# A change to a kernel

A Trainium2 kernel in raw Bass. Each change is traced through the code before it is run; then its result is given, and at the end why.

## The inputs

From the reference program:

~~~python
kernel_name = 'mk_gnn_resnorm_d4_gnn_r16_3f6014'
~~~

The reference program's inputs, by name, type and shape:

~~~text
x: float32 [1875, 256]
src: int32 [60000]
dst: int32 [60000]
edge_type_2: int32 [60000]
edge_type_8: int32 [60000]
L0_gnn_conv_weights: float32 [8, 4, 256, 64]
L0_gnn_attn_l: float32 [8, 4, 64]
L0_gnn_attn_r: float32 [8, 4, 64]
L0_gnn_h_bias: float32 [256]
L1_gnn_W_rel: float32 [2, 256, 256]
L1_gnn_b_rel: float32 [2, 256]
L1_gnn_W_ih: float32 [1024, 256]
L1_gnn_b_ih: float32 [1024]
L1_gnn_b_hh: float32 [1024]
L1_gnn_W1: float32 [128, 256]
L1_gnn_b1: float32 [128]
L1_gnn_W2: float32 [128, 128]
L1_gnn_b2: float32 [128]
L1_gnn_W3: float32 [256, 128]
L1_gnn_b3: float32 [256]
L2_gnn_W_proj1: float32 [256, 256]
L2_gnn_b_proj1: float32 [256]
L2_gnn_W_l1: float32 [256, 256]
L2_gnn_b_l1: float32 [256]
L2_gnn_W_r1: float32 [256, 256]
L2_gnn_W_proj2: float32 [256, 256]
L2_gnn_b_proj2: float32 [256]
L2_gnn_W_l2: float32 [256, 256]
L2_gnn_b_l2: float32 [256]
L2_gnn_W_r2: float32 [256, 256]
L3_gnn_weight: float32 [256, 256]
L3_gnn_attn_l: float32 [4, 64]
L3_gnn_attn_r: float32 [4, 64]
~~~

## The kernel

This version passes the check below. Parts that the changes do not touch are left out, as marked.

~~~python
import concourse.bass as bass
from concourse import mybir
from contextlib import ExitStack
F32 = mybir.dt.float32
F16 = mybir.dt.float16
BF16 = mybir.dt.bfloat16
I32 = mybir.dt.int32
SP, DVE, PE = mybir.EngineType.SP, mybir.EngineType.DVE, mybir.EngineType.PE
U16 = mybir.dt.uint16
ALU = mybir.AluOpType
ACT = mybir.ActivationFunctionType
AX = mybir.AxisListType
N = 1875
E = 60000
D = 256
P = 128
NT = -(-N // P)
NP = NT * P
NLAST = N - (NT - 1) * P
H = 4
HD = D // H
R8 = 8
R2 = 2
GR = 4
EP = GR * P * P
TILES = -(-E // P)
WIN = 16
WINS = -(-N // WIN)
NW = WINS * WIN
STEPS = E // P + WINS
SH = NT
KW = WIN * SH
PAD_DST = 2047
BIG = 1e30
EPS = 1e-5
Q = 4 * P
FW = D + H
PG = 4
NG = P // PG
OPG = PG // 2 + 1
AU = 32
AS = 8
A_N = (STEPS - AS) // AU
TABS_AT = 10
NFS = 8
SC = -(-STEPS // P)
SFULL = SC - 1
GTAIL = -(-(STEPS - SFULL * P) // PG)
KOW = PG * SC * P
assert SFULL * P <= 512 and PG * P <= 512 and PG * SC * 3 * H <= 512
GB = 7
NGB = TILES // GB
assert NGB * GB == TILES and NGB % 2 == 1
BATCH = 16 * GB
NSLOT = 3
GC_ER, GC_ET, GC_LOOP = 10, 2, 62
LINE = 4
RSTEPS = E // P + NT
RB = 4
RK, PACK = 4, 4096
OPACK = 2 ** 15
assert STEPS % 2 == 0 and AU % 2 == 0 and KW * WINS < OPACK
RBLK = -(-TILES // RB)
RRING = 32
NRB = RRING // RB
RG = 8
RGRP = -(-RSTEPS // RG)
RB8 = 8
ORING = 3
assert NT <= RRING - RB and RRING % RB == 0 and RG == 2 * RB
GROUPS = [(t, min(t + 4, NT)) for t in range(0, NT, 4)]
CW = NW // 4
CN = 3 * P
NC = NP // CN
STRIDE = -(-STEPS // LINE) * LINE
A_SLO, A_KEY, A_DJ, A_IDX, A_WS, A_WI, A_IOT = (STRIDE * i for i in range(7))
A_SEL = 7 * STRIDE
A_F = A_SEL + GR * STEPS
A_SUM = A_F + 4 * Q
A_DG = A_SUM + H * STEPS
A_BIG = A_DG + Q
A_W0 = A_BIG
A_XT0 = A_W0 + 2 * R8 * D
A_FS = A_XT0 + 2 * NP
A_IE = A_DG
A_RING = A_BIG
A_KO = A_RING + 2 * GB * FW
A_OHT = A_KO + 2048
A_ERW = A_OHT + 2048
A_ERS = A_ERW + WINS * 3 * H // 2
A_OH = A_OHT
A_SK = A_OH + AS * (P // 2 + KW)
A_EV = A_ERS
A_ET = A_KO
A_SELT = A_ET + 2 * 4 * P
A_S = A_RING + 4096
A_BA = A_S + H * Q
A_FA = A_ERS
A_CIN, A_CRF, A_CRB = A_SLO, A_WS, A_WS + Q
A_FL = A_DJ
A_NF, A_NL, A_NB = A_SEL + GB * FW, A_F, A_ERS + P * SC * H
assert A_S >= A_RING + 2 * GB * FW
G_EARLY = GR - 1
B_EARLY = -(-G_EARLY * P // GB)
A_OR = 2 * NP
A_TB = A_F + Q
A_DJR = A_F + 3 * Q
A_AL = A_SUM
A_HB = A_AL + H * Q
assert A_SK + 2 * AU <= A_ERS and GB * FW <= GR * STEPS
assert A_TB % LINE == 0 and A_OR + ORING * RG * P <= A_TB and RSTEPS <= Q
A_X = 0
A_XT = A_X + 2 * NP
A_B1 = A_XT + 2 * NP
A_B2 = A_B1 + NT * (D + 2 * H)
A_CH = A_B2 + 2 * NP
A_WT = A_CH + 2 * NW
A_REM = A_WT + 12 * D
A_BI = A_REM + D
A_END = A_BI + 4 * D
MW = 3 * D // 2
A_CNT = A_B1 + NT * MW
A_FB = A_WT - RRING * FW
assert A_FB >= A_HB + D and A_OR >= A_X + NT * D
assert A_CNT + NW <= A_CH and A_B1 + R2 * NT * MW <= A_WT and A_B1 + 12 * CN <= A_CNT
SPAN = (2048 + 1 - (P - 1)) // P - 1
assert A_FS + NFS * 2 * FW <= A_END and A_BA + H * Q <= A_FA and A_FA + H * Q <= A_NB and A_NB + Q <= A_END and A_NF + Q <= A_NL and A_CRB + Q <= A_X + (NT - 1) * D and A_CIN + 2 * Q <= A_FL and A_FL + 2 * Q <= A_WS and A_ERS + P * SC * H <= A_END and A_KO + 3 * KOW // 2 <= A_ERW
def build(nc, rec, x, xT, edge0, w0, a0l, a0r, cols, hrow, wrel, brow, wih, w1, w2, w3, b3, wp1, bp1, wl1, bl1, wr1, wp2, bp2, wl2, bl2, wr2,
          wt3, a3l, a3r, out):
    ctx = ExitStack()
    with ctx:
        sb = lambda n, s, d: ctx.enter_context(nc.sbuf_tensor(n, s, d))
        sem = lambda n: ctx.enter_context(nc.semaphore(n))
        feat_t = nc.dram_tensor("feat_table", (NP * R8, FW), F32).ap()
        rows_t = nc.dram_tensor("edge_rows", (P, TILES * FW), F32).ap()
        er_t = nc.dram_tensor("er_table", (NP * R8, H), F32).ap()
        xt_t = nc.dram_tensor("xt_table", (NP, D + 2 * H), F32).ap()
        sorted_t = nc.dram_tensor("sorted_records", (EP, 4), I32).ap()
        al_t = nc.dram_tensor("al_table", (NP, H), F32).ap()
        AR = sb("arena", [P, A_END], F32)
        ADJ = sb("adjacency", [P, R2, NW * SH], U16)
# ... lines 142 to 151 left out
        GI = sb("gather_idx", [P, 2, GB], I32)
        TCOL = sb("step_tile", [P, SC], F32)
        BC = sb("bias_cols", [P, 32], F32)
        ST = sb("ln_stats", [P, NT, 6], F32)
        MV = sb("ln_mean_var", [P, NT, 2], F32)
        RS = sb("ln_rstd", [P, NT], F32)
        RC = sb("recip_count", [P, NT], F32)
# ... lines 159 to 161 left out
        SCOL = sb("step_times_128", [P, SC], F32)
        NXT = sb("next_tile", [P, GR, 4], I32)
        FLG = sb("unsorted_flag", [P, 1], I32)
        FLF = sb("unsorted_count", [P, 3], F32)
        RD = sb("lane_ends", [P, 2, GR * H], F32)
        BANKS = ctx.enter_context(nc.psum_tensor("bank", [P, 8 * 512], F32))
        PS = [BANKS[:, 512 * i:512 * (i + 1)] for i in range(8)]
        def ar(off, *dims, dt=None):
            n = 1
            for d in dims:
                n *= d
            v = AR[:, off:off + n]
            if len(dims) == 2:
                v = v.rearrange("p (a b) -> p a b", b=dims[1])
            elif len(dims) == 3:
                v = v.rearrange("p (a b c) -> p a b c", b=dims[1], c=dims[2])
            return v
        EARLY = ADJ[:, :, :].rearrange("p r k -> p (r k)").bitcast(F32)
        RL = EARLY[:, 0:4 * Q].bitcast(I32)
        RLv = RL.rearrange("p (n f) -> p n f", f=4)
        LI = EARLY[:, 4 * Q:5 * Q].bitcast(I32)
        LJ = EARLY[:, 5 * Q:6 * Q].bitcast(I32)
        IDm = EARLY[:, 7 * Q:8 * Q]
        AT = EARLY[:, 8 * Q:8 * Q + 4 * Q * 2].rearrange("p (a n) -> p a n", a=2)
        TMP = EARLY[:, 16 * Q:20 * Q]
        VL = EARLY[:, 20 * Q:20 * Q + 128].rearrange("p (k n) -> p k n", k=2)
        ELS = EARLY[:, 21 * Q:21 * Q + NT * 64].rearrange("p (t n) -> p t n", n=64)
        SB0 = 24 * Q
        DT = EARLY[:, SB0:SB0 + Q]
        DLO, DHI = EARLY[:, SB0 + Q:SB0 + 2 * Q], EARLY[:, SB0 + 2 * Q:SB0 + 3 * Q]
        RT = EARLY[:, SB0 + 3 * Q:SB0 + 7 * Q].bitcast(I32)
        LD = EARLY[:, SB0 + 7 * Q:SB0 + 8 * Q]
# ... lines 194 to 196 left out
        CUR = EARLY[:, SB0 + 10 * Q + 16:SB0 + 10 * Q + 32]
        TOT = EARLY[:, SB0 + 10 * Q + 32:SB0 + 10 * Q + 48]
        RNK = EARLY[:, SB0 + 10 * Q + 48:SB0 + 10 * Q + 52]
        POS = EARLY[:, SB0 + 10 * Q + 52:SB0 + 10 * Q + 53].bitcast(I32)
        RS4 = EARLY[:, SB0 + 10 * Q + 56:SB0 + 10 * Q + 60].bitcast(I32)
        NTL = GR * P
        CMR = EARLY[:, SB0:SB0 + Q].bitcast(F16)[:, 0:RSTEPS]
        WSR = EARLY[:, SB0 + Q:SB0 + Q + RSTEPS]
        IDR = EARLY[:, SB0 + 2 * Q:SB0 + 2 * Q + RSTEPS]
        IDI = EARLY[:, SB0 + 3 * Q:SB0 + 3 * Q + RSTEPS].bitcast(I32)
        SELR = EARLY[:, 53 * Q:53 * Q + GR * RSTEPS // 2].bitcast(F16).rearrange("p (g s) -> p g s", g=GR)
        SEL16 = EARLY[:, 50 * Q:50 * Q + GR * STEPS // 2].bitcast(F16).rearrange("p (g s) -> p g s", g=GR)
        FL16 = EARLY[:, SB0 + 4 * Q:SB0 + 4 * Q + 3 * Q // 2].bitcast(F16).rearrange("p (f n) -> p f n", f=3)
        SLO, KEY, DJ, IDX, WS, IOT = (ar(o, STEPS) for o in (A_SLO, A_KEY, A_DJ, A_IDX, A_WS, A_IOT))
        OFF = ar(A_WI, STEPS // 2).bitcast(I32)
        WSI = ar(A_WS, STEPS).bitcast(I32)
        WSI2 = WSI.rearrange("p (n k) -> p n k", k=2)
        SEL = ar(A_SEL, GR, STEPS)
        Fl = ar(A_F, 4, Q)
        DST = Fl[:, 2, :].rearrange("p (g e) -> p g e", g=GR)
        SUM = ar(A_SUM, Q, H)
        AL = ar(A_AL, Q, H)
        DJR = ar(A_DJR, RSTEPS)
        RTAB = ar(A_TB, RSTEPS).bitcast(I32)
        HB = ar(A_HB, D)
        OHR = ar(A_OR, ORING, RG * P)
        DG = EARLY[:, 43 * Q:44 * Q]
        LKEY = EARLY[:, 44 * Q:44 * Q + GR * (P + 1)].rearrange("p (g e) -> p g e", g=GR)
        KEY16 = EARLY[:, 47 * Q:47 * Q + SC * P // 2].bitcast(F16).rearrange("p (c e) -> p c e", e=P)
        OFFP = EARLY[:, 45 * Q + 8:45 * Q + 8 + P * SC].bitcast(I32)
        ERF = EARLY[:, 48 * Q:48 * Q + WINS * H].rearrange("p (w h) -> p w h", h=H)
        ERG = EARLY[:, 49 * Q:49 * Q + WINS * H].rearrange("p (w h) -> p w h", h=H)
        OHS = [AR[:, A_OH + k * (P // 2 + KW):A_OH + k * (P // 2 + KW) + P // 2].bitcast(F16) for k in range(AS)]
        OHK = [AR[:, A_OH + k * (P // 2 + KW) + P // 2:A_OH + (k + 1) * (P // 2 + KW)].bitcast(F16) for k in range(AS)]
        EV = [AR[:, A_EV + k * KW:A_EV + (k + 1) * KW].bitcast(U16).rearrange("p (r k) -> p r k", r=R2) for k in range(AS)]
        W0 = ar(A_W0, 2, R8 * D)
        XT0 = ar(A_XT0, 2, NP)
        FS = ar(A_FS, NFS, 2 * FW).rearrange("p k (r d) -> p k r d", d=FW)
        IE = ar(A_IE, Q).bitcast(I32)
        SLOT = [ar(o, GB, FW) for o in (A_RING, A_RING + GB * FW, A_SEL)]
        KO = [AR[:, A_KO + k * KOW // 2:A_KO + (k + 1) * KOW // 2].bitcast(F16) for k in range(3)]
        ERW = AR[:, A_ERW:A_ERS].bitcast(BF16)
        ERWv = ERW.rearrange("p (w q h) -> p w q h", q=3, h=H)
        ERS, ERSf = AR[:, A_ERS:A_ERS + P * SC * H].rearrange("p (a c h) -> p a c h", c=SC, h=H), ar(A_ERS, P * SC * H)
        ET, SELT = ar(A_ET, 2, 4 * P), ar(A_SELT, 2, 4 * P)
        S, FA, BA = ar(A_S, H, Q), ar(A_FA, H, Q), ar(A_BA, H, Q)
        FL = ar(A_FL, 2, Q)
        NF, NL, NB, CRF, CRB = (ar(o, Q)[0:H, :] for o in (A_NF, A_NL, A_NB, A_CRF, A_CRB))
        CIF, CIB = (ar(A_CIN + Q * j, Q)[0:H, :] for j in range(2))
        UNR = EARLY[0:H, 43 * Q:44 * Q]
        FB, FBf = ar(A_FB, RRING, FW), ar(A_FB, RRING * FW)
        SK = ar(A_SK, 2, AU)
        SLO_KEY = ar(A_SLO, 2, STRIDE)
        X, XT = ar(A_X, NT, D), ar(A_XT, 2, NP)
        B1, B2 = ar(A_B1, NT, D), ar(A_B2, NT, D)
        MT = [AR[:, A_B1 + MW * i:A_B1 + MW * (i + 1)] for i in range(R2 * NT)]
        CNTS = ar(A_CNT, NW)
        def parts(i):
            return [MT[i].bitcast(BF16)[:, D * q:D * (q + 1)] for q in range(3)]
        WIDE = [AR[:, A_B1 + D * i:A_B1 + D * (i + 1)] for i in range(R2 * NT)]
        def chunk(at, k, wide):
            if wide:
                return AR[:, at[1] + k * NW:at[1] + (k + 1) * NW]
            return AR[:, at[0] + k * NW // 2:at[0] + (k + 1) * NW // 2].bitcast(F16)
        REM = ar(A_REM, D)
        CH1, CH2 = (A_XT + 2 * NP - NW, A_B1 + R2 * NT * D), (A_CH, A_CH)
        CNTX = ar(A_XT, NW)
# ... lines 264 to 268 left out
        CH = ar(A_CH, 2, NW)
        HC = [ar(A_WT + 1024 + k * 2 * CN, 2, CN) for k in range(2)]
        WREL = ar(A_WT, 2 * R2, D).rearrange("p (k r) n -> p k r n", k=2)
        WIH = ar(A_WT + 1024, 2, 3 * D)
# ... lines 273 to 277 left out
        BROW = ar(A_BI, 4 * D)
        BPF = AR[:, A_BI:A_BI + 2 * D].bitcast(BF16)
        BP = BPF.rearrange("p (b n) -> p b n", n=D)
        BHI, BMID, BLO = (AR[:, A_CH + 2 * D * j:A_CH + 2 * D * (j + 1)].bitcast(BF16) for j in range(3))
        BREM = ar(A_CH + 6 * D, 4 * D)
        GT = ar(A_B1, 6, CN)
        CC, HN, X1, X2 = ar(A_B1 + 6 * CN, 2, CN), ar(A_B1 + 8 * CN, 2, CN), ar(A_B1 + 10 * CN, CN), ar(A_B1 + 11 * CN, CN)
        names = """bias_ready turn_cols kb_mm ld_rec ld_w0 ld_xt ld_at ld_e3 consts fields idx_mm idx_ev vl_done tab_mm tab_ev tab_st feat_mm
            feat_ev diag_done bc_mm sel_free collected cmp_done ws_mm selr_ready djr_mm sel_ready fld_mm fld_ev steps_done a_oh a_mm a_ev a_add
            pool_link lane_mm lane_ev flags_in flags_mm tail_ready tail_mm cin_ready cin_mm exp_ready exp_done
            alpha_ready als_mm als_ev r_oh r_wgt r_mm ld_hb ld_x ld_bc ld_wt1 ht_ready ht_add
            var_ready std_ready ln_done xt_mm xt_eva xt_evd h_mm h_ev m_mm m_ev chunk_ready chunk_used agg_eva
# ... lines 290 to 295 left out
        g_done = [sem(f"scores_gathered{i}") for i in range(NSLOT)]
        row_dma = [sem(f"row_buffer_moved{i}") for i in range(NRB)]
        fs_all = [16 * len(range(k, 4 * NT, NFS)) for k in range(NFS)]
        g3 = [sem(f"rows_gathered{i}") for i in range(len(GROUPS))]
        r_st = [sem(f"rows_stored{i}") for i in range(NSLOT)]
        REL = S3.rearrange("p a b -> p (a b)")[0:1, 0:RBLK - NRB].bitcast(I32)
        def offsets(engine, step, n, most, table=OFF):
            return nc.values_load_multi_w_load_instructions(
                table[0:1, bass.ds(step, n)],
                engines=[engine], min_val=0, max_val=most,
                skip_runtime_bounds_check_because="window and tile numbers of the walk stay in range for any sorted edges")[1]
        def kc_total(n):
            return PG // 2 * n + min(n, GTAIL)
        block = ctx.enter_context(nc.Block())
        @block.sync
        def _(sp):
            sp.dma_start(RL.rearrange("p (g n) -> p g n", g=GR),
# ... lines 313 to 327 left out
            def store_scores():
                sp.wait_ge(s["tab_ev"], 2)
                sp.dma_start(er_t.rearrange("(t p r) h -> p t (r h)", p=P, r=R8), ELS[:, :, 32:64]).then_inc(s["er_st"], 16)
            for i in range(NT * 4):
                if i == 0:
                    store_scores()
                sp.wait_ge(s["feat_ev"], i + 1)
                sp.wait_ge(s["tab_st"], i + 1)
                c, k = i % 4, i % NFS
                sp.dma_start(ftr[i // 4, :, 2 * c:2 * c + 2, :], FS[:, k, :, :]).then_inc(row_dma[k], 16)
            rows_b = rows_t.rearrange("p (t d) -> p t d", d=FW)
            for b in range(NGB):
                k = b % NSLOT
                sp.wait_ge(g_done[k], BATCH * (b // NSLOT + 1))
                sp.dma_start(rows_b[:, GB * b:GB * (b + 1), :], SLOT[k]).then_inc(r_st[k], 16)
            for k in range(NSLOT):
                sp.wait_ge(r_st[k], 16 * ((NGB + NSLOT - 1 - k) // NSLOT))
            sp.dma_start(HB[0:1, :], hrow).then_inc(s["ld_hb"], 16)
            def first_weights():
                for r in range(R2):
                    sp.dma_start(WREL[:, :, r, :], wrel[r, :, :].rearrange("(k p) n -> p k n", k=2)).then_inc(s["ld_wt1"], 16)
                for i, b in enumerate((brow[0:1, :], brow[1:2, :], b3)):
                    sp.dma_start(BROW[0:3, D * i:D * (i + 1)], b.broadcast_to([3, D])).then_inc(s["ld_wt1"], 16)
            def load_x():
                sp.wait_ge(s["a_add"], STEPS + 1)
                sp.wait_ge(s["ht_ready"], 1)
                sp.dma_start(X[:, 0:NT - 1, :], x[0:(NT - 1) * P, :].rearrange("(t p) d -> p t d", p=P)).then_inc(s["ld_x"], 16)
                sp.dma_start(X[0:NLAST, NT - 1, :], x[(NT - 1) * P:N, :]).then_inc(s["ld_x"], 16)
            for b in range(RBLK):
                t0, t1 = RB * b, min(RB * (b + 1), TILES)
                if b == 0:
                    sp.wait_ge(s["collected"], NGB)
                if b == (A_S - A_FB) // (RB * FW):
                    sp.wait_ge(s["als_mm"], H)
                if b >= NRB:
# ... lines 363 to 400 left out
        def _(pool):
            g = nc.gpsimd
            g.memset(ident[:, :], 0.0).then_inc(s["pool_link"], 1)
            g.memset(ones[:, :], 1.0)
            g.memset(ones16[:, :], 1.0)
            pool.wait_ge(s["pool_link"], 1)
            g.affine_select(out=ident[:, :], in_=ident[:, :], compare_op=ALU.not_equal, fill=1.0, base=0,
                            pattern=[[-1, P]], channel_multiplier=1)
            g.memset(ident16[:, :], 0.0).then_inc(s["pool_link"], 1)
            pool.wait_ge(s["pool_link"], 2)
            g.affine_select(out=ident16[:, :], in_=ident16[:, :], compare_op=ALU.not_equal, fill=1.0, base=0,
                            pattern=[[-1, P]], channel_multiplier=1)
            g.iota(iota128[:, :], pattern=[[1, P]], base=0, channel_multiplier=0, allow_small_or_imprecise_dtypes=True)
            g.iota(iota480[:, :], pattern=[[1, R2 * KW]], base=0, channel_multiplier=0, allow_small_or_imprecise_dtypes=True)
            g.iota(iota16[:, :], pattern=[[1, WIN]], base=0, channel_multiplier=0, allow_small_or_imprecise_dtypes=True)
            g.iota(IOT, pattern=[[1, STEPS]], base=0, channel_multiplier=0, allow_small_or_imprecise_dtypes=True)
            g.iota(pcol[:, :], pattern=[[P, GR]], base=0, channel_multiplier=1, allow_small_or_imprecise_dtypes=True)
            g.iota(w16col[:, :], pattern=[[0, 1]], base=0, channel_multiplier=WIN, allow_small_or_imprecise_dtypes=True)\
             .then_inc(s["consts"], 1)
            pool.wait_ge(s["flag_ready"], 1)
            unsorted = pool.value_load(FLG[0:1, 0:1], min_val=0, max_val=EP)
            with pool.If(unsorted >= 1):
                g.memset(TRI, 1.0).then_inc(s["srt_t"], 1)
                g.memset(TRIT, 1.0).then_inc(s["srt_t"], 1)
                pool.wait_ge(s["srt_t"], 2)
                g.affine_select(out=TRI, in_=TRI, compare_op=ALU.is_gt, fill=0.0, base=0,
                                pattern=[[-1, P]], channel_multiplier=1)
                g.affine_select(out=TRIT, in_=TRIT, compare_op=ALU.is_gt, fill=0.0, base=0,
                                pattern=[[1, P]], channel_multiplier=-1).then_inc(s["srt_tv"], 1)
                with pool.Fori(0, NTL) as i:
                    pool.wait_ge(s["srt_e"], i + 1)
                    pool.sem_inc(s["pool_gate"], 1)
                    g.indirect_dma_start(out=sorted_t, out_offset=bass.IndirectOffsetOnAxis(ap=POS, axis=0),
                                         in_=RS4, in_offset=None).then_inc(s["srt_put"], 16)
                pool.wait_ge(s["srt_put"], 16 * NTL)
                pool.dma_start(RL.rearrange("p (g n) -> p g n", g=GR),
                               sorted_t.rearrange("(g t e) f -> t g (e f)", g=GR, t=P)).then_inc(s["ld_sorted"], 16)
            pool.wait_ge(s["er_st"], 16)
            pool.dma_start(ERF, er_t[0:NW * R8, :].rearrange("(w c) h -> c w h", c=P)).then_inc(s["er_ld"], 16)
            g.memset(SUM[:, TILES:Q, :], 0.0).then_inc(s["pool_link"], 1)
            pool.wait_ge(s["idx_ev"], 1)
            for k in range(NFS):
                pool.wait_ge(row_dma[k], fs_all[k])
            pool.wait_ge(s["sel_free"], 1)
            for b in range(NGB):
                k = b % NSLOT
                if b >= NSLOT:
                    pool.wait_ge(r_st[k], 16 * (b // NSLOT))
                    pool.wait_ge(s["collected"], b - NSLOT + 1)
                for j in range(GB):
                    g.indirect_dma_start(out=SLOT[k][:, j, :], out_offset=None, in_=feat_t,
                                         in_offset=bass.IndirectOffsetOnAxis(ap=IE[:, GB * b + j:GB * b + j + 1], axis=0))\
                     .then_inc(g_done[k], 16)
            pool.wait_ge(s["ld_e3"], 16)
            pool.wait_ge(s["t_st"], 32 * len(GROUPS))
            for t in range(NT):
                g.indirect_dma_start(out=AG3[:, t, :], out_offset=None, in_=al_t,
                                     in_offset=bass.IndirectOffsetOnAxis(ap=E3[:, 0, t:t + 1], axis=0)).then_inc(g3[t // 4], 16)
                g.indirect_dma_start(out=G3[:, t, :], out_offset=None, in_=xt_t,
                                     in_offset=bass.IndirectOffsetOnAxis(ap=E3[:, 1, t:t + 1], axis=0)).then_inc(g3[t // 4], 16)
        @block.scalar
        def _(act):
            a = nc.scalar
            def row_scores(i):
                c, k = i % 4, i % NFS
                a.activation(FS[:, k, :, D:FW], ELS[:, i // 4, 8 * c:8 * c + 8].rearrange("p (r h) -> p r h", h=H), ACT.Copy).then_inc(s["tab_st"], 1)
            for i in range(NT * 4):
                if i == NFS:
# ... lines 469 to 472 left out
                if i >= NFS:
                    act.wait_ge(row_dma[i % NFS], 16 * (i // NFS))
                a.activation(FS[:, i % NFS, :, 0:D], PS[i % 4][:, :].rearrange("p (r d) -> p r d", d=D), ACT.Copy).then_inc(s["feat_ev"], 1)
                if i >= NFS:
                    row_scores(i)
            def collect(b):
                act.wait_ge(g_done[b % NSLOT], BATCH * (b // NSLOT + 1))
                a.activation(SUM[:, GB * b:GB * (b + 1), :], SLOT[b % NSLOT][:, :, D:FW], ACT.Copy).then_inc(s["collected"], 1)
            ZN = NW * SH * R2 // 2
            Z0 = 44 * Q
            ZW = Z0 // NG
            def zero(lo, hi):
                return a.activation(EARLY[:, lo:hi], ones[:, 0:1].to_broadcast([P, hi - lo]), ACT.Copy, scale=0.0)
# ... lines 486 to 490 left out
            for g in range(NG):
                if g >= 3:
                    act.wait_ge(s["er_mm"], g - 2)
                for j in range(PG // 2, PG):
                    act.wait_ge(s["kb_mm"], PG * g + j + 1)
                    a.activation(KO[g % 3][:, 512 * j:512 * j + SFULL * P], PS[j][:, 0:SFULL * P], ACT.Copy).then_inc(s["kc_ev"], 1)
                if g < GTAIL:
                    a.activation(KO[g % 3][:, PG * 512:PG * 512 + PG * P], PS[6 + g % 2][:, 0:PG * P], ACT.Copy)\
                     .then_inc(s["kc_ev"], 1)
                zero(ZW * g, ZW * (g + 1))
                if g % 3 == 0 and g:
                    collect(g // 3 - 1)
            act.wait_ge(s["er_mm"], NG)
            for c in range(SC):
                act.wait_ge(s["et_mm"], c + 1)
                if c >= 2:
                    act.wait_ge(s["sc_mm"], c - 1)
                n = min(P, STEPS - P * c)
                a.activation(ET[0:n, c % 2, :], PS[4 + c % 2][0:n, :], ACT.Copy).then_inc(s["et_ev"], 1)
                z = Z0 + (ZN - Z0) // SC * c
                cleared = zero(z, z + (ZN - Z0) // SC if c < SC - 1 else ZN)
                if c % 2:
                    collect(GC_ER + c // 2)
            cleared.then_inc(s["a_add"], 1)
            def a_evac(i, st):
                act.wait_ge(s["a_mm"], i * AU + (st + 1))
                a.activation(EV[st % AS].rearrange("p r k -> p (r k)"), PS[4 + st % 4][:, 0:R2 * KW], ACT.Copy)\
                 .then_inc(s["a_ev"], 1)
            for st in range(AS):
                a_evac(0, st)
            got = GC_ER + GC_ET
            for n in range(A_N):
                for u in range(AU):
                    a_evac(n, AS + u)
                    due = GC_ER + GC_ET + (GC_LOOP - GC_ER - GC_ET) * (AU * n + u + 1) // (A_N * AU)
                    while got < due:
                        collect(got)
                        got += 1
            for st in range(AS + A_N * AU, STEPS):
                a_evac(0, st)
            for b in range(got, B_EARLY):
                collect(b)
            for g in range(GR):
                if g == G_EARLY:
                    for b in range(max(got, B_EARLY), NGB):
                        collect(b)
                act.wait_ge(s["lane_mm"], g + 1)
                a.activation(S[:, :, P * g:P * (g + 1)], PS[g][:, :].rearrange("p (h e) -> p h e", h=H), ACT.Copy)\
                 .then_inc(s["lane_ev"], 1)
# ... lines 540 to 542 left out
            for h in range(H):
                act.wait_ge(s["als_mm"], h + 1)
                a.activation(AL[:, :, h], PS[h][:, :], ACT.Copy).then_inc(s["als_ev"], 1)
            def ln_sqrt(n):
                act.wait_ge(s["var_ready"], n)
                a.activation(RS[:, :], MV[:, :, 1], ACT.Sqrt).then_inc(s["std_ready"], 1)
            def xt_evac(n):
                for q in range(4):
                    act.wait_ge(s["xt_mm"], 8 * n + 2 * q + 1)
                    w = min(512, NP - 512 * q)
                    a.activation(XT[:, 0, 512 * q:512 * q + w], PS[2 * q][:, 0:w], ACT.Copy).then_inc(s["xt_eva"], 1)
            ln_sqrt(1)
            xt_evac(0)
            act.wait_ge(s["ld_bc"], 16)
            def message(n, bank, wide):
                dst = WIDE[n % (R2 * NT)] if wide else parts(n % (R2 * NT))[0]
                a.activation(dst, PS[bank][:, 0:D], ACT.Relu).then_inc(s["hi_ready"], 1)
            def messages1(wide):
# ... lines 561 to 574 left out
                for c in range(R2 * SH):
# ... lines 576 to 578 left out
                    a.activation(chunk(CH1, c % 2, wide), ADJ[:, r, :].rearrange("p (n s) -> p n s", s=SH)[:, :, sh],
                                 ACT.Copy).then_inc(s["chunk_ready"], 1)
            act.wait_ge(s["flag_ready"], 2)
            large = act.value_load(FLG[0:1, 0:1], min_val=0, max_val=P)
# ... lines 583 to 586 left out
            def agg_evac(dst, total):
                act.wait_ge(s["chunk_used"], total)
                for j in range(4):
                    a.activation(dst[:, 1, CW * j:CW * (j + 1)], PS[4 + j][:, 0:CW], ACT.Copy).then_inc(s["agg_eva"], 1)
            agg_evac(XT, R2 * SH)
            funcs = (ACT.Sigmoid, ACT.Sigmoid, ACT.Tanh, ACT.Tanh, ACT.Sigmoid, ACT.Sigmoid)
# ... lines 593 to 606 left out
            for v in range(2):
                def messages2(wide):
                    def cast(c):
                        if c >= 2:
                            act.wait_ge(s["chunk_used"], (R2 + v) * SH + c - 1)
                        a.activation(chunk(CH2, c % 2, wide), ADJ[:, 0, :].rearrange("p (n s) -> p n s", s=SH)[:, :, c],
                                     ACT.Copy).then_inc(s["chunk_ready"], 1)
                    for t in range(NT):
                        act.wait_ge(s["p_mm"], NT * v + t + 1)
# ... lines 616 to 631 left out
            for t in range(NT):
                act.wait_ge(s["t_mm"], t + 1)
                a.activation(XT3[:, t, :], PS[t % 4][:, 0:D + 2 * H], ACT.Copy).then_inc(s["t_ev"], 1)
            for q, (t0, t1) in enumerate(GROUPS):
                act.wait_ge(s["s3_ready"], q + 1)
# ... lines 637 to 640 left out
        def _(dve):
            v = nc.vector
            chain = [0]
            def link(ins):
                chain[0] += 1
                ins.then_inc(s["dve_link"], 1)
                dve.wait_ge(s["dve_link"], chain[0])
            LDv = LD.rearrange("p (g e) -> p g e", g=GR)
            LIf = EARLY[:, 7 * Q:8 * Q].rearrange("p (g e) -> p g e", g=GR)
            def sort_records():
                n = [0]
                def slink(ins):
                    n[0] += 1
                    ins.then_inc(s["srt_link"], 1)
                    dve.wait_ge(s["srt_link"], n[0])
# ... lines 656 to 681 left out
                K = 3
# ... lines 683 to 757 left out
            CMP = TMP[:, 0:STEPS // 2 + 1].bitcast(F16)[:, 0:STEPS]
            v.tensor_scalar(CMP, IOT, cnt[:, 1:2], None, ALU.is_ge).then_inc(s["cmp_done"], 1)
# ... lines 760 to 772 left out
            v.tensor_copy(FL16.rearrange("p f n -> p (f n)"), Fl[:, 0:3, :].rearrange("p f n -> p (f n)")).then_inc(s["sel_ready"], 1)
            dve.wait_ge(s["fld_mm"], 1)
            v.tensor_copy(SLO[:, 0:512], PS[4][:, :])
            v.tensor_copy(SLO[:, 512:STEPS], PS[5][:, 0:STEPS - 512]).then_inc(s["fld_ev"], 1)
# ... lines 777 to 796 left out
            v.scalar_tensor_tensor(RTAB, IDI, float(FW * PACK), WSR, ALU.mult, ALU.add).then_inc(s["steps_done"], 1)
# ... lines 798 to 810 left out
            v.scalar_tensor_tensor(DJR, WSR, -float(P) / D, PS[4][:, 0:RSTEPS], ALU.mult, ALU.add).then_inc(s["sel_free"], 1)
# ... lines 812 to 835 left out
            def rest_of_links(k):
                if k == 0:
                    v.memset(NB[:, Q - 1:Q], 0.0)
                    link(v.tensor_tensor(NB[:, 0:Q - 1], UNR[:, 0:Q - 1], NL[:, 1:Q], ALU.mult))
                else:
                    row = (NB, NL)[k - 1]
                    link(v.tensor_scalar(row, row, -1.0, BIG, ALU.add, ALU.mult))
# ... lines 843 to 851 left out
            def compare(g):
                for j in range(PG // 2):
                    dve.wait_ge(s["kb_mm"], PG * g + j + 1)
                    v.tensor_scalar(KO[g % 3][:, 512 * j:512 * j + SFULL * P], PS[j][:, 0:SFULL * P], pcol[:, 0:1], None, ALU.is_equal)\
                     .then_inc(s["oht"], 1)
                dve.wait_ge(s["kc_ev"], kc_total(g + 1))
                half = KO[g % 3][:, PG // 2 * 512:KOW if g < GTAIL else PG * SFULL * P]
                v.tensor_scalar(half, half, pcol[:, 0:1], None, ALU.is_equal).then_inc(s["oht"], 1)
            def sum_parts(g):
                dve.wait_ge(s["er_mm"], g + 1)
                n = PG * SC
                v.tensor_reduce(ERSf[:, n * H * g:n * H * (g + 1)],
                                PS[4 + g % 2][:, 0:n * 3 * H].rearrange("p (s q h) -> p s h q", q=3, h=H), AX.X, ALU.add)\
                 .then_inc(s["er_red"], 1)
# ... lines 866 to 872 left out
            for c in range(SC):
                n = min(P, STEPS - P * c)
                if c >= 2:
                    dve.wait_ge(s["sc_mm"], c - 1)
                v.tensor_scalar(SELT[0:n, c % 2, :], IOT[0:n, 0:Q], TCOL[0:n, c:c + 1], None, ALU.is_equal).then_inc(s["selt"], 1)
            link(v.tensor_scalar(WSI, WS, float(KW), None, ALU.mult))
            link(v.tensor_single_scalar(OFF, WSI2[:, :, 1], 15, ALU.logical_shift_left))
            link(v.tensor_tensor(OFF, OFF, WSI2[:, :, 0], ALU.bitwise_or))
            def pair_offsets(step, n):
                low = KW * (WINS - 1)
                pairs = offsets(DVE, step, n // 2, low * (OPACK + 1))
                at = []
                for pair in pairs:
                    for half in (pair & (OPACK - 1), pair >> 15):
                        at.append(nc.s_assert_within(half, 0, low, skip_runtime_bounds_check_because="a window's number times its width"))
                return at
            def onehots(st, lo, key):
                v.tensor_scalar(OHS[st % AS], iota128[:, :], lo, None, ALU.is_equal)
                v.tensor_scalar(OHK[st % AS], iota480[:, :], key, None, ALU.is_equal).then_inc(s["a_oh"], 1)
            def add_step(i, st, off):
                dve.wait_ge(s["a_ev"], i * AU + (st + 1))
                dve.wait_ge(s["a_add"], i * AU + (st + 1))
                dst = ADJ[:, :, bass.ds(off, KW)]
                v.tensor_tensor(dst, dst, EV[st % AS], ALU.add).then_inc(s["a_add"], 1)
            dve.wait_ge(s["a_add"], 1)
            def step_cols(st):
                return SLO[:, st:st + 1], KEY[:, st:st + 1]
            for st in range(AS):
                onehots(st, *step_cols(st))
            with dve.Fori(0, A_N) as i:
                offs = pair_offsets(i * (AU // 2), AU)
                dve.wait_ge(s["a_oh"], i * AU + AS)
                v.tensor_copy(SK, SLO_KEY[:, :, bass.ds(i * AU + AS, AU)]).then_inc(s["turn_cols"], 1)
                dve.wait_ge(s["turn_cols"], i + 1)
                for u in range(AU):
# ... lines 908 to 910 left out
            for st in range(A_N * AU, STEPS):
                add_step(0, st, offs[st - A_N * AU])
                if st + AS < STEPS:
                    onehots(AS + st, *step_cols(AS + st))
            dve.wait_ge(s["a_add"], STEPS + 1)
            v.memset(X[:, NT - 1, :], 0.0).then_inc(s["ht_ready"], 1)
            flat = lambda ap: ap.rearrange("p h n -> p (h n)")
# ... lines 918 to 920 left out
            def scan(dst, src, back, ops, heads, lo, hi):
                rev = (lambda ap: ap[:, ::-1]) if back else (lambda ap: ap)
                for h in heads:
                    ins = v.tensor_tensor_scan(rev(dst[:, h, P * lo:P * hi]), rev(FL[:, back, P * lo:P * hi]),
                                               rev(src[:, h, P * lo:P * hi]), -BIG if ops[0] == ALU.add else 0.0, *ops)
                return ins
# ... lines 927 to 966 left out
            def weigh(b):
                t0, t1 = RB * b, min(RB * (b + 1), TILES)
                dve.wait_ge(row_dma[b % NRB], fs_all[b % NRB] + 16 * (b // NRB + 1))
                q = RB * (b % NRB)
                rows = FB[:, q:q + t1 - t0, 0:D].rearrange("p t (h d) -> p t h d", h=H)
                al = AL[:, t0:t1, :].rearrange("p t (h a) -> p t h a", a=1).to_broadcast([P, t1 - t0, H, HD])
                v.tensor_tensor(rows, rows, al, ALU.mult).then_inc(s["r_wgt"], 1)
            def places(i):
                n = min(RG, RSTEPS - RG * i)
                if i >= ORING:
                    dve.wait_ge(s["r_mm"], RG * (i - ORING + 1))
                v.tensor_tensor(OHR[:, i % ORING, 0:n * P].rearrange("p (s j) -> p s j", j=P),
                                iota128[:, :].rearrange("p (a j) -> p a j", a=1).to_broadcast([P, n, P]),
                                DJR[:, RG * i:RG * i + n].rearrange("p (s a) -> p s a", a=1).to_broadcast([P, n, P]),
                                ALU.is_equal).then_inc(s["r_oh"], 1)
            dve.wait_ge(s["alpha_ready"], H)
            for k in range(NSLOT):
                dve.wait_ge(r_st[k], 16 * ((NGB + NSLOT - 1 - k) // NSLOT))
            for i in range(RGRP):
                places(i)
                if i == 0:
# ... lines 988 to 1023 left out
            def xt_evac(n):
                for q in range(4):
                    dve.wait_ge(s["xt_mm"], 8 * n + 2 * q + 2)
                    w = min(512, NP - 512 * q)
                    v.tensor_copy(XT[:, 1, 512 * q:512 * q + w], PS[2 * q + 1][:, 0:w]).then_inc(s["xt_evd"], 1)
            def bias_parts(n):
                row = lambda ap: ap[0:3, 0:n * D]
                part = lambda q: ident[0:3, q:q + 1]
                link(v.tensor_copy(row(BHI), row(BROW)))
                link(v.tensor_tensor(row(BREM), row(BROW), row(BHI), ALU.subtract))
                link(v.tensor_copy(row(BMID), row(BREM)))
                link(v.tensor_tensor(row(BLO), row(BREM), row(BMID), ALU.subtract))
                link(v.tensor_scalar(row(BPF), row(BHI), part(0), None, ALU.mult))
                link(v.scalar_tensor_tensor(row(BPF), row(BMID), part(1), row(BPF), ALU.mult, ALU.add))
                v.scalar_tensor_tensor(row(BPF), row(BLO), part(2), row(BPF), ALU.mult, ALU.add).then_inc(s["bias_ready"], 1)
                dve.wait_ge(s["bias_ready"], n - 2)
# ... lines 1040 to 1043 left out
            def rest(n, slot, bank, done, before):
                hi, mid, lo = parts(slot)
                dve.wait_ge(s["hi_ready"], n + 1)
                if before:
                    dve.wait_ge(done, before)
                link(v.scalar_tensor_tensor(REM, PS[bank][:, 0:D], 0.0, hi, ALU.max, ALU.subtract))
                link(v.tensor_copy(mid, REM))
                v.tensor_tensor(lo, REM, mid, ALU.subtract).then_inc(done, 1)
            def no_rest(n, done):
                dve.wait_ge(s["hi_ready"], n + 1)
                dve.sem_inc(s["dve_link"], 2)
                dve.sem_inc(done, 1)
# ... lines 1056 to 1063 left out
            def agg_evac(dst, total):
                dve.wait_ge(s["chunk_used"], total)
                for j in range(4):
                    v.tensor_copy(dst[:, 0, CW * j:CW * (j + 1)], PS[j][:, 0:CW])
                v.memset(dst[:, :, NW:NP], 0.0).then_inc(s["agg_evd"], 1)
# ... lines 1069 to 1184 left out
        def _(pe):
# ... lines 1186 to 1215 left out
            def score_tables():
                pe.wait_ge(s["vl_done"], 4)
                for t in range(NT):
                    for k in range(2):
                        ins = mm(PS[6 + t // 8][:, 64 * (t % 8):64 * (t % 8 + 1)], XT0[:, k, P * t:P * (t + 1)],
                                 VL[:, k, :], start=(k == 0), stop=(k == 1))
                ins.then_inc(s["tab_mm"], 1)
            def last_destinations():
                pe.wait_ge(s["diag_done"], 1)
                pe.wait_ge(s["idx_ev"], 1)
                mm(PS[4][:, :], ones[:, :], DG, start=True, stop=True).then_inc(s["bc_mm"], 1)
            def windows_begun():
                pe.wait_ge(s["tab_ev"], 2)
                pe.wait_ge(s["cmp_done"], 1)
                CMP = TMP[:, 0:STEPS // 2 + 1].bitcast(F16)[:, 0:STEPS]
                mm(PS[5][:, :], ones16[:, :], CMP[:, 0:512], start=True, stop=True)
                mm(PS[6][:, 0:STEPS - 512], ones16[:, :], CMP[:, 512:STEPS], start=True, stop=True)
                mm(PS[7][:, 0:RSTEPS], ones16[:, :], CMR, start=True, stop=True).then_inc(s["ws_mm"], 1)
            def select(lhs, b0):
                for (bank, lo, hi) in ((b0, 0, 512), (b0 + 1, 512, STEPS)):
                    for g in range(GR):
                        ins = mm(PS[bank][:, 0:hi - lo], lhs(g), SEL16[:, g, lo:hi], start=(g == 0), stop=(g == GR - 1))
                return ins
            def step_field(n, f):
                if n == 0:
                    pe.wait_ge(s["sel_ready"], 1)
                if n >= 2:
                    pe.wait_ge(s["fld_ev"], n - 1)
                select(lambda g: FL16[:, f, P * g:P * (g + 1)], 4 + 2 * (n % 2)).then_inc(s["fld_mm"], 1)
            def step_keys(c):
                pe.wait_ge(s["fld_ev"], 2)
                if c >= 2:
                    pe.wait_ge(s["key_ev"], c - 1)
                n = min(P, STEPS - P * c)
                for g in range(GR):
                    ins = mm(PS[6 + c % 2][0:n, 0:P + 1], SEL[:, g, P * c:P * c + n], LKEY[:, g, :],
                             start=(g == 0), stop=(g == GR - 1))
                ins.then_inc(s["key_mm"], 1)
            def row_places():
                pe.wait_ge(s["selr_ready"], 1)
                pe.wait_ge(s["steps_done"], 1)
                for g in range(GR):
                    ins = mm(PS[4][:, 0:RSTEPS], FL16[:, 2, P * g:P * (g + 1)], SELR[:, g, :], start=(g == 0), stop=(g == GR - 1))
                ins.then_inc(s["djr_mm"], 1)
            between = {TABS_AT: score_tables, 16: last_destinations, 19: windows_begun, 22: lambda: step_field(0, 0),
                       24: lambda: step_field(1, 2), 27: lambda: step_field(2, 1)}
# ... lines 1262 to 1265 left out
            for i in range(4 * NT):
# ... lines 1267 to 1269 left out
                if i >= 4:
                    pe.wait_ge(s["feat_ev"], i - 3)
                for k in range(2):
                    ins = mm(PS[c][:, :], XT0[:, k, P * t:P * (t + 1)], W0[:, k, 512 * c:512 * (c + 1)],
# ... lines 1274 to 1279 left out
            ins.then_inc(s["flags_mm"], 1)
            pe.wait_ge(s["steps_done"], 1)
            pe.wait_ge(s["erw_ready"], 1)
            pe.wait_ge(s["key_ev"], SC)
            pe.wait_ge(s["feat_ev"], NT * 4)
            def broadcast_keys(g):
                for j in range(PG):
# ... lines 1287 to 1298 left out
            def er_group(g):
                offs = offsets(PE, PG * SC * g, PG * SC, 3 * H * (WINS - 1), OFFP)
                pe.wait_ge(s["oht"], OPG * (g + 1))
                if g >= 2:
                    pe.wait_ge(s["er_red"], g - 1)
                for j in range(PG):
                    for c in range(SC if g < GTAIL else SFULL):
                        k = SC * j + c
                        lo = 512 * j + P * c if c < SFULL else 512 * PG + P * j
                        ins = mm(PS[4 + g % 2][:, 3 * H * k:3 * H * (k + 1)], KO[g % 3][:, lo:lo + P],
                                 ERW[:, bass.ds(offs[k], 3 * H)], start=True, stop=True)
                ins.then_inc(s["er_mm"], 1)
# ... lines 1311 to 1316 left out
            def step_transposes(c):
                n = min(P, STEPS - P * c)
                if c >= 2:
                    pe.wait_ge(s["et_ev"], c - 1)
                for h in range(H):
                    ins = tr(PS[4 + c % 2][0:n, P * h:P * (h + 1)], ERS[:, 0:n, c, h], ident[:, :])
                ins.then_inc(s["et_mm"], 1)
            step_transposes(0)
            for c in range(SC):
# ... lines 1326 to 1330 left out
                for g in range(GR):
                    ins = mm(PS[g][:, :], SELT[0:n, c % 2, P * g:P * (g + 1)], ET[0:n, c % 2, :], start=(c == 0), stop=False)
                ins.then_inc(s["sc_mm"], 1)
            pe.wait_ge(s["steps_done"], 1)
            def count(i, st):
                pe.wait_ge(s["a_oh"], i * AU + (st + 1))
                if st >= 4:
                    pe.wait_ge(s["a_ev"], i * AU + (st - 3))
                mm(PS[4 + st % 4][:, 0:R2 * KW], OHS[st % AS], OHK[st % AS], start=True, stop=True).then_inc(s["a_mm"], 1)
            for st in range(AS):
                count(0, st)
            with pe.Fori(0, A_N) as i:
                for u in range(AU):
                    count(i, AS + u)
            for st in range(AS + A_N * AU, STEPS):
                count(0, st)
            pe.wait_ge(s["collected"], B_EARLY)
            pe.wait_ge(s["pool_link"], 3)
            for g in range(GR):
                if g == G_EARLY:
                    pe.wait_ge(s["collected"], NGB)
                for h in range(H):
                    ins = mm(PS[g][:, P * h:P * (h + 1)], SUM[:, P * g:P * (g + 1), h], ident[:, :],
                             start=False, stop=(h == H - 1))
                ins.then_inc(s["lane_mm"], 1)
            pe.wait_ge(s["a_ev"], STEPS)
            for n in range(2):
                for i, (src, e, bank) in enumerate(((FA, P - 1, 5), (BA, 0, 4))):
# ... lines 1359 to 1368 left out
            def bias_rows(t):
                mm(BANKS[:, D * t:D * (t + 1)], ones[0:1, :], HB[0:1, :], start=(t % 2 == 0), stop=False, skip_group_check=True)
# ... lines 1371 to 1396 left out
            def transpose_x(n, src, ready, before):
                for q in range(4):
                    pe.wait_ge(ready, before + q + 1)
                    for k in range(2):
                        for j in range(min(4, NT - 4 * q)):
                            ins = tr(PS[2 * q + k][:, P * j:P * (j + 1)], src[:, 4 * q + j, P * k:P * (k + 1)], ident[:, :])
                        ins.then_inc(s["xt_mm"], 1)
                pe.wait_ge(s["xt_eva"], 4 * (n + 1))
                pe.wait_ge(s["xt_evd"], 4 * (n + 1))
# ... lines 1406 to 1409 left out
            def hidden(i):
                r, c = i // NC, i % NC
                if i >= 2:
                    pe.wait_ge(s["h_ev"], 2 * (i - 1))
                for fo in range(2):
                    for k in range(2):
                        ins = mm(PS[2 * (i % 2) + fo][:, 0:CN], WREL[:, k, r, P * fo:P * (fo + 1)],
                                 XT[:, k, CN * c:CN * (c + 1)], start=(k == 0), stop=(k == 1))
                    ins.then_inc(s["h_mm"], 1)
# ... lines 1419 to 1435 left out
                def products(wide):
                    for c in range(n):
                        pe.wait_ge(s["chunk_ready"], first + c + 1)
                        ch = chunk(at, c % 2, wide)
                        ms = [WIDE[c]] if wide else parts(c)
                        for q, m in enumerate(ms):
                            for fo in range(2):
                                for j in range(4):
                                    ins = mm(PS[4 * fo + j][:, 0:CW], m[:, P * fo:P * (fo + 1)], ch[:, CW * j:CW * (j + 1)],
                                             start=(c == 0 and q == 0), stop=(c == n - 1 and q == len(ms) - 1))
                        ins.then_inc(s["chunk_used"], 1)
# ... lines 1447 to 1454 left out
            def gates(c):
                for j in range(6):
                    if c:
                        pe.wait_ge(s["gate_ev"], 6 * c - 5 + j)
                    for k in range(2):
                        ins = mm(PS[j][:, 0:CN], WIH[:, k, P * j:P * (j + 1)], XT[:, k, CN * c:CN * (c + 1)],
                                 start=(k == 0), stop=(k == 1))
                    ins.then_inc(s["gate_mm"], 1)
# ... lines 1463 to 1553 left out
def kernel(**inputs):
    import concourse.bacc as bacc
    from concourse.bass_utils import run_bass_kernel_spmd as run
    nc = bacc.Bacc("TRN2", target_bir_lowering=False, num_devices=1)
    arrays, args = {}, []
    for name, a in layout(inputs):
        arrays["in_" + name] = a
        args.append(nc.dram_tensor("in_" + name, a.shape, mybir.dt.from_np(a.dtype), kind="ExternalInput").ap())
    args.append(nc.dram_tensor("out_0", (N, D), F32, kind="ExternalOutput").ap())
    build(nc, *args)
    r = run(nc, [arrays], core_ids=[0])
    return r.results[0]["out_0"]
~~~

## The check

Each version is built for the chip and then run in the instruction-level simulator with its race detector on. The run must end, and the outputs must be finite and agree with the reference within bounds. A version can fail by a data race, a semaphore race, a deadlock, NaN or inf, wrong values, a read of memory that it has not written, or a refusal by the build. The simulator fills memory that was never written with NaN and refuses most reads of bytes that still belong to an earlier tile.

## Change 1, to the kernel above

~~~diff
--- before.py
+++ after.py
@@ -53,7 +53,6 @@
 assert NGB * GB == TILES and NGB % 2 == 1
 BATCH = 16 * GB
 NSLOT = 3
-GC_ER, GC_ET, GC_LOOP = 10, 2, 62
 LINE = 4
 RSTEPS = E // P + NT
 RB = 4
@@ -283,7 +282,7 @@
         GT = ar(A_B1, 6, CN)
         CC, HN, X1, X2 = ar(A_B1 + 6 * CN, 2, CN), ar(A_B1 + 8 * CN, 2, CN), ar(A_B1 + 10 * CN, CN), ar(A_B1 + 11 * CN, CN)
         names = """bias_ready turn_cols kb_mm ld_rec ld_w0 ld_xt ld_at ld_e3 consts fields idx_mm idx_ev vl_done tab_mm tab_ev tab_st feat_mm
-            feat_ev diag_done bc_mm sel_free collected cmp_done ws_mm selr_ready djr_mm sel_ready fld_mm fld_ev steps_done a_oh a_mm a_ev a_add
+            feat_ev diag_done bc_mm sel_free cmp_done ws_mm selr_ready djr_mm sel_ready fld_mm fld_ev steps_done a_oh a_mm a_ev a_add
             pool_link lane_mm lane_ev flags_in flags_mm tail_ready tail_mm cin_ready cin_mm exp_ready exp_done
             alpha_ready als_mm als_ev r_oh r_wgt r_mm ld_hb ld_x ld_bc ld_wt1 ht_ready ht_add
             var_ready std_ready ln_done xt_mm xt_eva xt_evd h_mm h_ev m_mm m_ev chunk_ready chunk_used agg_eva
@@ -297,7 +296,7 @@
         row_dma = [sem(f"row_buffer_moved{i}") for i in range(NRB)]
         fs_all = [16 * len(range(k, 4 * NT, NFS)) for k in range(NFS)]
         g3 = [sem(f"rows_gathered{i}") for i in range(len(GROUPS))]
-        r_st = [sem(f"rows_stored{i}") for i in range(NSLOT)]
+        r_st = [sem(f"rows_and_scores_moved{i}") for i in range(NSLOT)]
         REL = S3.rearrange("p a b -> p (a b)")[0:1, 0:RBLK - NRB].bitcast(I32)
         def offsets(engine, step, n, most, table=OFF):
             return nc.values_load_multi_w_load_instructions(
@@ -306,6 +305,8 @@
                 skip_runtime_bounds_check_because="window and tile numbers of the walk stay in range for any sorted edges")[1]
         def kc_total(n):
             return PG // 2 * n + min(n, GTAIL)
+        def moved(k, batches):
+            return 32 * ((batches + NSLOT - 1 - k) // NSLOT)
         block = ctx.enter_context(nc.Block())
         @block.sync
         def _(sp):
@@ -339,9 +340,10 @@
             for b in range(NGB):
                 k = b % NSLOT
                 sp.wait_ge(g_done[k], BATCH * (b // NSLOT + 1))
+                sp.dma_start(SUM[:, GB * b:GB * (b + 1), :], SLOT[k][:, :, D:FW]).then_inc(r_st[k], 16)
                 sp.dma_start(rows_b[:, GB * b:GB * (b + 1), :], SLOT[k]).then_inc(r_st[k], 16)
             for k in range(NSLOT):
-                sp.wait_ge(r_st[k], 16 * ((NGB + NSLOT - 1 - k) // NSLOT))
+                sp.wait_ge(r_st[k], moved(k, NGB))
             sp.dma_start(HB[0:1, :], hrow).then_inc(s["ld_hb"], 16)
             def first_weights():
                 for r in range(R2):
@@ -356,7 +358,7 @@
             for b in range(RBLK):
                 t0, t1 = RB * b, min(RB * (b + 1), TILES)
                 if b == 0:
-                    sp.wait_ge(s["collected"], NGB)
+                    sp.wait_ge(s["sc_mm"], SC)
                 if b == (A_S - A_FB) // (RB * FW):
                     sp.wait_ge(s["als_mm"], H)
                 if b >= NRB:
@@ -445,8 +447,7 @@
             for b in range(NGB):
                 k = b % NSLOT
                 if b >= NSLOT:
-                    pool.wait_ge(r_st[k], 16 * (b // NSLOT))
-                    pool.wait_ge(s["collected"], b - NSLOT + 1)
+                    pool.wait_ge(r_st[k], 32 * (b // NSLOT))
                 for j in range(GB):
                     g.indirect_dma_start(out=SLOT[k][:, j, :], out_offset=None, in_=feat_t,
                                          in_offset=bass.IndirectOffsetOnAxis(ap=IE[:, GB * b + j:GB * b + j + 1], axis=0))\
@@ -475,9 +476,6 @@
                 a.activation(FS[:, i % NFS, :, 0:D], PS[i % 4][:, :].rearrange("p (r d) -> p r d", d=D), ACT.Copy).then_inc(s["feat_ev"], 1)
                 if i >= NFS:
                     row_scores(i)
-            def collect(b):
-                act.wait_ge(g_done[b % NSLOT], BATCH * (b // NSLOT + 1))
-                a.activation(SUM[:, GB * b:GB * (b + 1), :], SLOT[b % NSLOT][:, :, D:FW], ACT.Copy).then_inc(s["collected"], 1)
             ZN = NW * SH * R2 // 2
             Z0 = 44 * Q
             ZW = Z0 // NG
@@ -498,8 +496,6 @@
                     a.activation(KO[g % 3][:, PG * 512:PG * 512 + PG * P], PS[6 + g % 2][:, 0:PG * P], ACT.Copy)\
                      .then_inc(s["kc_ev"], 1)
                 zero(ZW * g, ZW * (g + 1))
-                if g % 3 == 0 and g:
-                    collect(g // 3 - 1)
             act.wait_ge(s["er_mm"], NG)
             for c in range(SC):
                 act.wait_ge(s["et_mm"], c + 1)
@@ -509,8 +505,6 @@
                 a.activation(ET[0:n, c % 2, :], PS[4 + c % 2][0:n, :], ACT.Copy).then_inc(s["et_ev"], 1)
                 z = Z0 + (ZN - Z0) // SC * c
                 cleared = zero(z, z + (ZN - Z0) // SC if c < SC - 1 else ZN)
-                if c % 2:
-                    collect(GC_ER + c // 2)
             cleared.then_inc(s["a_add"], 1)
             def a_evac(i, st):
                 act.wait_ge(s["a_mm"], i * AU + (st + 1))
@@ -518,22 +512,12 @@
                  .then_inc(s["a_ev"], 1)
             for st in range(AS):
                 a_evac(0, st)
-            got = GC_ER + GC_ET
             for n in range(A_N):
                 for u in range(AU):
                     a_evac(n, AS + u)
-                    due = GC_ER + GC_ET + (GC_LOOP - GC_ER - GC_ET) * (AU * n + u + 1) // (A_N * AU)
-                    while got < due:
-                        collect(got)
-                        got += 1
             for st in range(AS + A_N * AU, STEPS):
                 a_evac(0, st)
-            for b in range(got, B_EARLY):
-                collect(b)
             for g in range(GR):
-                if g == G_EARLY:
-                    for b in range(max(got, B_EARLY), NGB):
-                        collect(b)
                 act.wait_ge(s["lane_mm"], g + 1)
                 a.activation(S[:, :, P * g:P * (g + 1)], PS[g][:, :].rearrange("p (h e) -> p h e", h=H), ACT.Copy)\
                  .then_inc(s["lane_ev"], 1)
@@ -981,7 +965,7 @@
                                 ALU.is_equal).then_inc(s["r_oh"], 1)
             dve.wait_ge(s["alpha_ready"], H)
             for k in range(NSLOT):
-                dve.wait_ge(r_st[k], 16 * ((NGB + NSLOT - 1 - k) // NSLOT))
+                dve.wait_ge(r_st[k], moved(k, NGB))
             for i in range(RGRP):
                 places(i)
                 if i == 0:
@@ -1344,11 +1328,13 @@
                     count(i, AS + u)
             for st in range(AS + A_N * AU, STEPS):
                 count(0, st)
-            pe.wait_ge(s["collected"], B_EARLY)
+            for k in range(NSLOT):
+                pe.wait_ge(r_st[k], moved(k, B_EARLY))
             pe.wait_ge(s["pool_link"], 3)
             for g in range(GR):
                 if g == G_EARLY:
-                    pe.wait_ge(s["collected"], NGB)
+                    for k in range(NSLOT):
+                        pe.wait_ge(r_st[k], moved(k, NGB))
                 for h in range(H):
                     ins = mm(PS[g][:, P * h:P * (h + 1)], SUM[:, P * g:P * (g + 1), h], ident[:, :],
                              start=False, stop=(h == H - 1))
~~~

### Trace

1. The hunks in order.
 - `GC_ER, GC_ET, GC_LOOP` are removed; they paced the ACT copies.
 - The semaphore `collected` leaves `names`.
 - `r_st` gets a new label, and `moved(k, batches)` is added, counting 32 per batch.
 - SP store loop: a second DMA `SUM <- SLOT[k][:, :, D:FW]` on `r_st[k]`. The final wait becomes `moved(k, NGB)`.
 - SP row loads: at `b == 0` the wait becomes `sc_mm >= SC`.
 - Pool gathers: `32 * (b // NSLOT)` on `r_st[k]`; the wait on `collected` goes.
 - ACT: `collect` and its four call places go, with their waits on `g_done`.
 - DVE: the wait before `places` uses `moved(k, NGB)`.
 - PE: the waits on `collected` become waits on three `r_st`, for `B_EARLY` and `NGB`.

2. Constants. TILES = 469, GB = 7, NGB = 67 and 67·7 = 469. WINS = 118, STEPS = 586, STRIDE = 588, SC = 5, NP = 1920, RSTEPS = 483. A_SEL = 4116, A_F = 6460, A_SUM = 8508, A_DG = 10852, A_BIG = A_RING = 11364, A_KO = 15004, A_S = 15460, A_OHT = 17052, A_ERW = 19100, A_ERS = 19808. A_WT = 19256, so A_FB = 19256 − 32·260 = 10936.

3. Is the new DMA legal and correctly shaped? Destination `SUM[:, 7b:7b+7, :]` is [128, 7, 4], 28 contiguous floats per partition. The source is [128, 7, 4] with step 260 and a contiguous last dim. Both are F32 in SBUF on SP, with partitions in dim 0. There is no cast and no PSUM. For b = 0 columns 0..6 are written, for b = 33 columns 231..237, for b = 66 columns 462..468. The Pool memset covers `SUM[:, TILES:Q, :]`, columns 469..511, so the two are disjoint and together complete.

4. Are the source bytes landed? SP has `sp.wait_ge(g_done[k], BATCH * (b // NSLOT + 1))`, 112 per batch, directly before the new DMA. All seven gathers of the batch must have finished. Gathers of batch b+3 cannot add to `g_done[k]` yet, because Pool waits for `r_st[k]` first. The full count therefore cannot be filled by later gathers.

5. Can the two DMAs on one semaphore satisfy a wait early? The Trainium skill warns that two DMAs in flight on one semaphore make intermediate counts meaningless. For slot 0, batch 0 gives at most 32. Pool waits for 32 before gathering b = 3, for 64 before b = 6, and for 32·22 = 704 before b = 66. Batches 0, 3, ..., 63 are 22 in number. Batch b+3's two DMAs need `g_done`, which needs that Pool wait, so only one batch per slot is in flight. Every wait is on a multiple of 32, which needs both full increments of every batch counted. No wait on a half count is left in the printed lines.

6. The counts in `moved`. For 55 batches: k = 0 gives 57//3 = 19, k = 1 gives 56//3 = 18, k = 2 gives 55//3 = 18; they sum to 55. For 67: 23, 22, 22, sum 67. The waits are reachable exactly.

7. Does PE read SUM only after it has landed? Groups 0..2 read columns 0..383. B_EARLY = ceil(384/7) = 55, and batches 0..54 write columns 0..384. Batch 55 starts at column 385, so an in-flight later batch does not touch what groups 0..2 read. Group 3 reads 384..511 after `moved(k, NGB)` on all slots and after `pool_link >= 3`, which covers the memset. That read is ordered.

8. The DMA may write SUM earlier than `collect` did, since ACT's first collect stood at g = 3. Does something else live in floats 8508..10556 then? Fl is 6460..8508; DJR starts at 7996 and ends at 8479. Slot 2 is 4116..5936. IE starts at 10852, HB is 10556..10812. W0, XT0 and FS start at 11364 or later. The early scratch is in ADJ, another tensor. The remaining users are AL, which ACT writes after `als_mm`, and B1, used much later. The earliest new write follows Pool's `sel_free`, `idx_ev` and `row_dma` waits and then `g_done`. No early conflict appears in the printed layout.

9. AL overlays SUM: is ACT's write ordered behind the DMA now that ACT no longer waits on `g_done`? The chain is SUM DMA → `r_st` → PE lane transposes → PE `als_mm` → `act.wait_ge(s["als_mm"], h + 1)`. PE matmuls complete in program order, and the wait is on the transposes' side of the chain. This is the closing order for both the read and the rewrite.

10. Reuse of the slots by Pool: formerly the wait for ACT's collect protected the score columns. Now the reader is the SP DMA, whose completion is in `r_st`, and 32 per batch includes it. Closed by `pool.wait_ge(r_st[k], 32 * (b // NSLOT))`.

11. The `b == 0` row-load wait is the riskiest replacement. Blocks of 4·260 = 1040 floats start at 10936; blocks 0..3 cover 10936..15096. At b = (15460 − 10936)//1040 = 4 the wait on `als_mm` takes over. What lies under blocks 0..3?
 - IE, 10852..11364: read by gathers, all finished because `g_done` is behind the final `r_st`.
 - Slots 0 and 1, 11364..15004: their readers are SP's two DMAs, finished by `sp.wait_ge(r_st[k], moved(k, NGB))`.
 - KO[0] and ET, 15004..15096: KO is read by `er_group` on PE, before the scoring matmuls; ET[·, 0] is read by the matmuls that increment `sc_mm`.
 SC = 5 increments exist, one per c, and the fifth follows every ET read in PE order. KO's writers signal `oht` or `kc_ev`, and PE waits on `oht`; the wait for `et_ev` is in lines left out at the scoring loop. S begins at 15460, beyond 15096, and OHS at 17052. So `sc_mm >= SC` covers the printed users.

12. Did `collected >= NGB` give another order that is lost? It implied that ACT had passed the step evacuations. EV is at 19808 and up, not under blocks 0..3. `load_x` carries its own `a_add` and `ht_ready` waits. The call places of `load_x` and `first_weights` are left out; WT overlaps FA at A_ERS, which `collected` would not have protected either, so that order must come from elsewhere. ACT's later writes to S (15460 on) and XT (over slot 2) follow PE's `r_st` waits.

13. Deadlock? SP in the store loop needs only gathers; gathers need `r_st`, which SP fills, plus `sel_free` from DVE. For b = 0 SP waits on `sc_mm`, which PE reaches with ACT, DVE and the er table whose store SP issued earlier. In the printed lines nothing PE needs before the fifth `sc_mm` comes from SP after this point. PE's `r_st` waits come after the scoring. ACT has fewer waits than before. No cycle appears.

14. Leftover names: `collected` and `collect` have no printed use outside the diff's removed lines. Places left out cannot be read, but the diff covers every printed use. DVE's new wait is a superset of its old meaning and also covers slot 2 under OHR (3840..6912).

15. The copied bits are the same F32 values that ACT's Copy wrote, so values should agree. The riskiest new access is the row load of blocks 0..3 over ET's first floats, closed by `sp.wait_ge(s["sc_mm"], SC)`; next is PE's SUM read, closed by the three `r_st` waits. No fault was found, and a pass is expected.

Verdict before the run: it passes the check (chance of passing: 90 in 100).

### Result

The version passed the check. It also gave the right result on a Trainium2 chip.

## Why change 1 passed

A near version failed with a data race:

~~~text
RaceCondition: Single-core race (core 0)
WRITE(arena) without proper synchronization with prior op READ(arena) which is PE instruction #976, but this WRITE is only synchronized with PE instructions through #207. The current op is SDMA packets on HWDGE queue of SP (qSPDynamicHW) engines 0,1,2,3,4,5,6,7,8,9,10,11,12,13,14,15 (#207 on engine 0).
Prior Instruction I-14923 :  PE Matmult out=[dt.float32@bank_set+2048:[[4096, 128], [1, 12]]] in=[dt.bfloat16@arena_set:R[PE_tmp_14921][[47216, 128], [1, 12]], dt.float16@arena_set+30008:[[47216, 128], [1, 128]]] start_tensor_calc=True stop_tensor_calc=True tile_size=(128, 128) tile_position=(0, 0) 
[cut]
~~~

From that version to this one (the hunks that bear on the fault; 5 others are left out):

~~~diff
--- before.py
+++ after.py
@@ -340,8 +341,8 @@
                 k = b % NSLOT
                 sp.wait_ge(g_done[k], BATCH * (b // NSLOT + 1))
-                sp.dma_start(SUM[:, GB * b:GB * (b + 1), :], SLOT[k][:, :, D:FW]).then_inc(sc_cp[b >= B_EARLY], 16)
+                sp.dma_start(SUM[:, GB * b:GB * (b + 1), :], SLOT[k][:, :, D:FW]).then_inc(r_st[k], 16)
                 sp.dma_start(rows_b[:, GB * b:GB * (b + 1), :], SLOT[k]).then_inc(r_st[k], 16)
             for k in range(NSLOT):
-                sp.wait_ge(r_st[k], 16 * ((NGB + NSLOT - 1 - k) // NSLOT))
+                sp.wait_ge(r_st[k], moved(k, NGB))
             sp.dma_start(HB[0:1, :], hrow).then_inc(s["ld_hb"], 16)
             def first_weights():
@@ -358,5 +359,5 @@
                 t0, t1 = RB * b, min(RB * (b + 1), TILES)
                 if b == 0:
-                    sp.wait_ge(sc_cp[1], 16 * (NGB - B_EARLY))
+                    sp.wait_ge(s["sc_mm"], SC)
                 if b == (A_S - A_FB) // (RB * FW):
                     sp.wait_ge(s["als_mm"], H)
~~~

The weakest place is the removal of `collected`. In the old kernel ACT's last `collect` calls stood after its earlier `lane_mm` waits, so `collected >= NGB` also told SP that PE had finished the er and scoring matmuls. With the scores copied by DMA, gathers and copies alone say nothing about those PE matmuls; the message finds the write synchronized only with PE instructions through #207, while the read is #976.

The row loads start at A_FB = 10936, 1040 floats per block, so block 3 covers 14056 to 15096. KO[0] starts at A_KO = 15004. The near version waited there on `sc_cp[1]`, at 16·(67 − 55) = 192: completions of SP's own copies. Its message names a PE read at fp16 offset 30008, which is float 15004, writing 12 columns from fp32 offset 2048, which is bank 4. That is an `er_group` matmul reading KO[0]. The write's address is not printed, so block 3 is likely.

The version at hand has `sp.wait_ge(s["sc_mm"], SC)`. The fifth `sc_mm` follows every `er_group` matmul on PE, and the Trainium skill states that matmuls complete in program order. So KO and ET are read before the load is issued. The deciding rule is the code's: a wait orders only what precedes its increments.

The trace in hindsight. Step 11 decided it: it placed KO[0] and ET at 15004 to 15096 under the row loads and closed them with `sc_mm >= SC`, the pair of lines that the near version's message bears out. Step 15 named ET's first floats as the riskiest; the message names KO, at the same address and under the same wait. The recounted layout, 55 and 67 batches, and the 704 of the last slot-0 wait agree with the code. Step 1 miscounts: the diff removes five call places of `collect`, not four, though the one for `range(got, B_EARLY)` never ran because `got` was already 62; nothing later rests on it. Steps 11 and 12 leaned on left-out lines for the `et_ev` wait and the call places of `load_x` and `first_weights`; the pass settles those for the simulator, and the chip run gave the right result.

When a copy moves from a compute engine to a DMA and its semaphore goes, list what else that semaphore implied about other engines, and check each later write over shared bytes against a wait on what those readers' engine raises after the reads, or on what another engine raises after waiting for that.
